# A change to a kernel

A Trainium2 kernel in raw Bass. Each change is traced through the code before it is run; then its result is given, and at the end why.

## The inputs

From the reference program:

~~~python
kernel_name = 'mk_conv_attn_hybrid_d2_conv_nhwc768_r4_42ea50'
~~~

The reference program's inputs, by name, type and shape:

~~~text
x: float32 [8, 16, 16, 192]
L0_conv_n1_w: float32 [192]
L0_conv_n1_b: float32 [192]
L0_conv_qkv_w: float32 [192, 576]
L0_conv_qkv_b: float32 [576]
L0_conv_proj_w: float32 [192, 192]
L0_conv_proj_b: float32 [192]
L0_conv_rel_pos_h: float32 [27, 16]
L0_conv_rel_pos_w: float32 [27, 16]
L0_conv_n2_w: float32 [192]
L0_conv_n2_b: float32 [192]
L0_conv_lin1_w: float32 [192, 768]
L0_conv_lin1_b: float32 [768]
L0_conv_lin2_w: float32 [768, 192]
L0_conv_lin2_b: float32 [192]
L1_attn_W_qkv: float32 [192, 576]
L1_attn_b_qkv: float32 [576]
L1_attn_W_out: float32 [192, 192]
L1_attn_b_out: float32 [192]
L1_ffn_phi: float32 [4, 256, 192]
L1_ffn_w1: float32 [4, 192, 768]
L1_ffn_b1: float32 [4, 768]
L1_ffn_w2: float32 [4, 768, 192]
L1_ffn_b2: float32 [4, 192]
~~~

## The kernel

This version passes the check below. Parts that the changes do not touch are left out, as marked.

~~~python
from contextlib import ExitStack
import concourse.bass as bass
from concourse import mybir
P = 128
F32 = mybir.dt.float32
F32R = mybir.dt.float32r
BF16 = mybir.dt.bfloat16
ALU = mybir.AluOpType
ACT = mybir.ActivationFunctionType
AX = mybir.AxisListType
B, H, W, D = 8, 16, 16, 192
T = H * W
TT = T // P
PAIRS = B // 2
NT = 2 * TT
N = NT * P
R1 = D - P
MLP = 4 * D
MC = MLP // P
WS, NH, HD = 14, 12, 16
G, HG = 3, 4
HP = NH // 2
HALF = WS // 2
QT = HALF * WS
QR = HALF * W
EW = W - WS
EREAL = 2 * H * EW
EPAD = WS * WS - EW * EW
EKEYS = EREAL + EPAD
UH = 2
MAIN = 2 * NH // UH
UNITS = MAIN + NH // UH
OUTS = UNITS // 2
V_BANKS = 7, 6, 5
REL_BANKS = (2, 4, 5, 1), (7, 3, 6, 0)
AH, AD = 3, 64
NE, NS = 4, 256
ST = NE * NS // P
CQ, CK, CV = 0, G * P, 2 * G * P
CL1 = CV + D
CA = CL1 + MLP
CAV = CA + 3 * P
CPHI = CA + 3 * D
CW1 = CPHI + NE * NS
WALL = CW1 + NE * MLP
CHUNK = 256
N1, CQB, CKB, N2, L1B = (2 * G + n for n in (0, 4, 6, 8, 12))
E1B = L1B + MC
NCHUNK = WALL // CHUNK
QKV_CHUNKS = -(-CL1 // CHUNK)
QKV = QKV_CHUNKS * CHUNK
A_CHUNKS = CW1 // CHUNK
L2ROW = 96
VB = 7 * HD
EPS = 1e-5
NEG = -1.0e30
def build(nc, x, xe, wall0, wall1, rel, wp, w2a, w2e, bias_cols, bias_rows, b2r, c_ident, c_keys,
          c_border, c_mask, out):
    with ExitStack() as ctx:
        def sb(name, shape, dt=F32):
            return ctx.enter_context(nc.sbuf_tensor(name, shape, dt))
        def sem(name):
            return ctx.enter_context(nc.semaphore(name))
        xres = sb("xres", [P, B * TT, D])
        ws = sb("ws", [P, 4, CW1], F32R)
        with nc.sbuf_tensor("room", [P, 4 * (WALL - CW1)], F32) as room:
            pass
        wx = sb("wx", [P, 4, WALL - CW1], F32R)
        xs = sb("xs", [P, 3, N + P + 4 * QT], F32R)
        ident = sb("ident", [P, P])
        wproj = sb("wproj", [P, 2, 2, D])
        bcol = sb("bcol", [P, 48])
        brow = sb("brow", [P, 2, D])
        stage = sb("stage", [P, 2, CHUNK])
        st6 = sb("st6", [P, NT + 1, 6])
# ... lines 76 to 78 left out
        xn = sb("xn", [P, NT + 1, 256])
        xt = sb("xt", [P, 2, N + P])
        nm = sb("nm", [P, 2, HG])
        rs = sb("rs", [P, 2, HG])
        cnm = nm.rearrange("p a b -> p (a b)").rearrange("p (a b) -> p a b", b=2)
        AREA = 16640
        area = sb("area", [P, AREA])
        ps = ctx.enter_context(nc.psum_tensor("ps", [P, 8, 512], F32))
        def views(spec):
            got, at = [], 0
            for shape in spec:
                size = 1
                for n in shape:
                    size *= n
                v = area[:, at:at + size]
                if len(shape) == 2:
                    v = v.rearrange("p (a b) -> p a b", b=shape[1])
                elif len(shape) == 3:
                    v = v.rearrange("p (a b c) -> p a b c", b=shape[1], c=shape[2])
                elif len(shape) == 4:
                    v = v.rearrange("p (a b c d) -> p a b c d", b=shape[1], c=shape[2], d=shape[3])
                got.append(v)
                at += size
            assert at <= AREA, at
            return got
# ... lines 104 to 116 left out
        (hT, w2l) = views([(MC, N), (MC, D)])
        CAT = MC * N + MC * D
        (_, cqk, cq2, cv, _, cp, cpt, co) = views([
            (CAT,), (2, 2, N), (2, 2, N), (2 * NT, AH, AD + 1), (376,), (2, 3 * P), (2, 3 * P), (NT, D)])
        CU = 2 * AH
        CUNITS = PAIRS * CU
        (dd, dt_, _, ct, bc, w2x, b2row) = views([
            (2, 2, NE * NS), (4, 2, T), (ST * 2,), (ST, N), (N,), (NE * MC, D), (NE, D)])
        yy = area[:, 0:2 * ST * (D + 1)].rearrange("p (b s d) -> p b s d", b=2, d=D + 1)
        hTd = area[:, 2 * ST * (D + 1):2 * ST * (D + 1) + MC * N].rearrange("p (a b) -> p a b", b=N)
        slots = [ws[:, k, 0:NE * 2 * NS] for k in range(3)]
        dstat = sb("dstat", [P, 5, 2 * ST])
        ncm, csum, rcs = (dstat[:, k, :] for k in range(3))
        pm = dstat[:, 3:5, :].rearrange("p a b -> p (a b)").rearrange("p (n s) -> p n s", s=ST)
        nrm, rrs = sb("nrm", [P, NT]), sb("rrs", [P, NT])
        identb = sb("identb", [P, P], BF16)
        maskb = sb("maskb", [P, P], BF16)
        ot0, ot1 = area[:, AREA - 2 * N:AREA - N], area[:, AREA - N:AREA]
        ld_x, ld_w, ld_c, ld_l2, ld_w2, ld_p, ld_e, ld_q, ld_r = (
            sem(n) for n in ("ld_x", "ld_w", "ld_c", "ld_l2", "ld_w2", "ld_p", "ld_e", "ld_q", "ld_r"))
# ... lines 137 to 140 left out
        ln_mv, ln_rstd, ln_xn, ln_tr, ln_tr_e, ln_xt, ln_xt_e, ln_hi, ln_split = (
            sem(n) for n in ("ln_mv", "ln_rstd", "ln_xn", "ln_tr", "ln_tr_e", "ln_xt", "ln_xt_e", "ln_hi", "ln_split"))
# ... lines 143 to 156 left out
        d_l, d_ra, d_rv, d_rt, d_pm, d_nm, d_bt, d_bc, d_cs, d_ce = (
            sem(n) for n in ("d_l", "d_ra", "d_rv", "d_rt", "d_pm", "d_nm", "d_bt", "d_bc", "d_cs", "d_ce"))
        d_ncm, d_dt, d_rc, d_own, d_dn, d_dtr, d_de, d_da = (
            sem(n) for n in ("d_ncm", "d_dt", "d_rc", "d_own", "d_dn", "d_dtr", "d_de", "d_da"))
        d_st, d_sh, d_ss, d_h, d_gelu, d_y, d_ye, d_o, d_res, stored = (
            sem(n) for n in ("d_st", "d_sh", "d_ss", "d_h", "d_gelu", "d_y", "d_ye", "d_o", "d_res", "stored"))
        mm = nc.tensor.matmul
        def product(out_, wcols, xcols, weights_moving=False):
            x0, x1, x2 = xcols
            c0, c1 = wcols
            w_ = ws[:, :, c0:c1] if c0 < CW1 else wx[:, :, c0 - CW1:c1 - CW1]
            pairs = [(w_[:, 0], x0), (w_[:, 1], x0), (w_[:, 0], x1), (w_[:, 2], x2), (w_[:, 3], x2)]
            for n, (wp_, xp_) in enumerate(pairs):
                l, r = (xp_, wp_) if weights_moving else (wp_, xp_)
                last = mm(out_, l, r, start=n == 0, stop=n == len(pairs) - 1)
            return last
        def xcols(a, b):
            return [xs[:, k, a:b] for k in range(3)]
        def scols(a, b):
            return [s[:, a:b] for s in slots]
        def loop(eng, body):
            with eng.Fori(0, PAIRS - 1) as it:
                body(it, True)
            body(PAIRS - 1, False)
        def unit(u):
            if u < MAIN:
                return QR, 2, 2 * QT, u // HP, u % HP
            return P, 1, EKEYS, None, u - MAIN
        def operands(a):
            return a % 2 * G + a // 2
        from_one = dict(pe=(a_v, a_s, b_y, d_st, d_o, d_y, o_proj), dve=(o_res, b_res, a_on, d_res, d_ye, d_ss),
                        act=(b_gelu, d_gelu, a_pta))
        def start_counts(eng, name):
            for s_ in from_one[name]:
                eng.sem_inc(s_, 1)
        def slot_cols(t, b, h):
            return t.rearrange("p (e b s) -> p e b s", e=NE, b=2)[:, 2 * h:2 * h + 2, b, :]
        gate = [sem(f"gate_{n}") for n in ("pe", "dve", "pool")]
        def gated(eng, n):
            eng.sem_inc(gate[n], 1)
        def position_terms(copy, cols, q):
            got = ps[:, REL_BANKS[cols][q], 0:384].rearrange("p (k a x) -> p a k x", k=4, a=2 * G)
            for r in range(HG):
                rows = slice(64 * (r % 2) + 32 * cols, 64 * (r % 2) + 32 * cols + 32)
                to = qs[rows, r // 2 * 2 * G:(r // 2 + 1) * 2 * G].rearrange("p a (y x) -> p a y x", x=W)
                to = to.rearrange("p a y x -> p a x y") if cols else to
                last = copy(to[:, :, 4 * q:4 * q + 4, :], got[32 * r:32 * r + 32])
            return last
        block = ctx.enter_context(nc.Block())
        @block.sync
        def _(sp):
            sp.dma_start(xres[:, 0:NT, :], x[0:N].rearrange("(t p) d -> p t d", p=P)).then_inc(ld_x, 16)
            sp.dma_start(xedge, xe[0]).then_inc(ld_x, 16)
            for k, wall in enumerate((wall0, wall1)):
                sp.dma_start(first[:, k], wall[:, 0:QKV]).then_inc(ld_q, 16)
            for dst, src in ((ident[:], c_ident), (bcol[:], bias_cols), (brow[:], bias_rows), (kc, c_keys),
                             (kec, c_border), (pt[:, 0, 0, 0:P], c_mask)):
                sp.dma_start(dst, src).then_inc(ld_c, 16)
            sp.wait_ge(setup_pool, 3)
            for r in range(HG):
                q = slice(32 * r, 32 * r + 32)
                sp.dma_start(relt[q, :, q], rel[q]).then_inc(ld_p, 16)
            sp.dma_start(xres[:, NT:, :], x[N:].rearrange("(t p) d -> p t d", p=P)).then_inc(ld_r, 16)
            sp.dma_start(wproj[:], wp).then_inc(ld_r, 16)
            for n in range(1, PAIRS):
                sp.wait_ge(ln_xn, n)
                sp.dma_start(xedge, xe[n]).then_inc(ld_e, 16)
            sp.wait_ge(o_res, 1 + 2 * PAIRS)
            sp.dma_start(w2l, w2a).then_inc(ld_l2, 16)
            sp.wait_ge(o_res, 1 + 4 * PAIRS)
            sp.dma_start(w2x, w2e).then_inc(ld_w2, 16)
            sp.dma_start(b2row, b2r).then_inc(ld_w2, 16)
            for it in range(PAIRS):
                sp.wait_ge(d_res, 1 + NT * (it + 1))
                sp.dma_start(out[it * N:(it + 1) * N].rearrange("(t p) d -> p t d", p=P),
                             xres[:, it * NT:(it + 1) * NT, :]).then_inc(stored, 16)
            sp.wait_ge(stored, 16 * PAIRS)
        @block.gpsimd
        def _(pool):
            nc.gpsimd.memset(mhalf[:], -0.5).then_inc(setup_pool, 1)
            pool.wait_ge(setup_pool, 1)
            nc.gpsimd.memset(ot1[R1:P, :], 1.0).then_inc(setup_pool, 1)
            pool.wait_ge(setup_pool, 2)
            nc.gpsimd.memset(relt.rearrange("p a b -> p (a b)"), 0.0).then_inc(setup_pool, 1)
            pool.wait_ge(setup_pool, 3)
            def norm_scale(f, tiles, k):
                pool.wait_ge(ln_mv, f + 1)
                gated(pool, 2)
                nc.gpsimd.tensor_scalar(rstd[:, 0:tiles], mv[:, 0:tiles, 1], EPS, 1.0, ALU.add, ALU.mult)\
                    .then_inc(pool_own, 1)
                pool.wait_ge(pool_own, k)
                nc.gpsimd.tensor_tensor(rstd[:, 0:tiles], rstd[:, 0:tiles], mhalf[:, 0:tiles], ALU.pow)\
                    .then_inc(ln_rstd, 1)
            def split_chunk(c, k, experts=False, final=False):
                pool.wait_ge(ld_w, (c - QKV_CHUNKS) * 32 + 32)
                gated(pool, 2)
                to, cols = ws, bass.ds(c * CHUNK, CHUNK)
                if experts:
                    to, cols = wx, bass.ds(c * CHUNK - CW1, CHUNK)
                nc.gpsimd.tensor_copy(to[:, 0, cols], stage[:, 0, :]).then_inc(pool_own, 1)
                nc.gpsimd.tensor_copy(to[:, 2, cols], stage[:, 1, :]).then_inc(pool_own, 1)
                pool.wait_ge(pool_own, k + 2)
                nc.gpsimd.tensor_tensor(to[:, 1, cols], stage[:, 0, :], to[:, 0, cols].bitcast(F32), ALU.subtract)\
                    .then_inc(pool_own, 1)
                nc.gpsimd.tensor_tensor(to[:, 3, cols], stage[:, 1, :], to[:, 2, cols].bitcast(F32), ALU.subtract)\
                    .then_inc(pool_own, 1)
                pool.wait_ge(pool_own, k + 4)
                pool.sem_inc(w_split, 1)
                if final:
                    return
                cols2 = bass.ds((c + 1) * CHUNK, CHUNK)
                pool.dma_start(stage[:, 0, :], wall0[:, cols2]).then_inc(ld_w, 16)
                pool.dma_start(stage[:, 1, :], wall1[:, cols2]).then_inc(ld_w, 16)
# ... lines 270 to 275 left out
            assert per * (PAIRS - 1) == rest
            def body(it, nxt, chunks):
                n = 4 * per + 1
                base = it * n + k0
# ... lines 280 to 292 left out
                nc.gpsimd.tensor_copy(kef[:, :, 0:WS * EW].rearrange("p a (y x) -> p a y x", x=EW),
                                      kf[:, :, 0:WS * W].rearrange("p a (y x) -> p a y x", x=W)[:, :, :, WS:W])\
                                          .then_inc(a_kae, 1)
                nc.gpsimd.tensor_copy(kef[:, :, EREAL // 2:EREAL], kf[:, :, WS * W:T]).then_inc(a_kae, 1)
                pool.wait_ge(a_qa, it * 4 + 4)
                pool.wait_ge(a_qw, it * 4 + 4)
                gated(pool, 2)
                nc.gpsimd.tensor_copy(qb[:, :, 0:EREAL // 2].rearrange("p a (y x) -> p a y x", x=EW),
                                      qs.rearrange("p a (y x) -> p a y x", x=W)[:, :, :, WS:W]).then_inc(a_qb, 1)
                nc.gpsimd.tensor_copy(qb[:, :, EREAL // 2:EREAL], qs[:, :, WS * W:T]).then_inc(a_qb, 1)
                if nxt:
                    norm_scale(it + 1, NT + 1, base + 1)
# ... lines 305 to 311 left out
            def dispatch_combine(n):
                for s in range(ST):
                    pool.wait_ge(d_rc, n * ST + s + 1)
                    nc.gpsimd.tensor_tensor(dt_[:, s % 4], dt_[:, s % 4],
                                            rcs[:, 2 * s:2 * s + 2].unsqueeze(2).broadcast_to([P, 2, T]), ALU.mult)\
                        .then_inc(d_dn, 1)
                pool.wait_ge(d_bc, n + 1)
                for s in range(ST):
                    nc.gpsimd.tensor_tensor(ct[:, s, :], ct[:, s, :], bc, ALU.add).then_inc(d_cs, 1)
            for ph in range(1, 4):
                for n in range(PAIRS):
                    if ph == 3 and n:
                        dispatch_combine(n - 1)
                    k1 += 1
                    norm_scale(4 * ph + n, NT, k1)
                    upto = min(NCHUNK, A_CHUNKS + max(0, 4 * ph + n - 4) + 2 * max(0, 4 * ph + n - 8))
                    if ph == 1 and n == 1:
                        pool.wait_ge(o_res, 1 + 2 * PAIRS)
                    while chunk < upto:
                        split_chunk(chunk, k1, experts=chunk >= A_CHUNKS, final=chunk == NCHUNK - 1)
                        k1 += 4
                        chunk += 1
            dispatch_combine(PAIRS - 1)
        @block.vector
        def _(dve):
            V = nc.vector
            start_counts(dve, "dve")
            def tiles_of(n, tiles):
                return [xres[:, n * NT + j, :] for j in range(NT)] + ([xedge] if tiles > NT else [])
            def front_norm(f, n, tiles, used=()):
                front_stats(f, n, tiles)
                front_scale(f, n, tiles, range(tiles), used)
            def front_stats(f, n, tiles):
                xt_ = tiles_of(n, tiles)
                if tiles > NT:
                    dve.wait_ge(ld_e, 16 * n)
                for j in range(tiles):
                    last = V.bn_stats(st6[:, j, :], xt_[j])
                last.then_inc(dve_own, 1)
                dve.wait_ge(dve_own, f + 1)
                gated(dve, 1)
                for j in range(tiles):
                    last = V.bn_aggr(mv[:, j, :], st6[:, j, :])
                last.then_inc(ln_mv, 1)
            def front_scale(f, n, tiles, js, used=()):
                xt_ = tiles_of(n, tiles)
                if js[0] == 0:
                    dve.wait_ge(ln_rstd, f + 1)
                    dve.wait_ge(ln_tr, 2 * f)
                    for s_, v_ in used:
                        dve.wait_ge(s_, v_)
                for j in js:
                    V.tensor_scalar(xn[:, j, 0:D], xt_[j], mv[:, j, 0:1], rstd[:, j:j + 1], ALU.subtract, ALU.mult)
                    last = V.tensor_scalar(xn[:, j, D:256], xt_[j][:, P:D], mv[:, j, 0:1], rstd[:, j:j + 1],
                                           ALU.subtract, ALU.mult)
                if js[-1] == tiles - 1:
                    last.then_inc(ln_xn, 1)
            def front_split(f, tiles, *used, parts=(0, 1, 2)):
                c = tiles * P
                if 0 in parts:
                    dve.wait_ge(ln_xt, 2 * f + 2)
                    if tiles > NT:
                        dve.wait_ge(ln_xt_e, f + 1)
                    for s_, v_ in used:
                        dve.wait_ge(s_, v_)
                    V.tensor_copy(xs[:, 0, 0:c], xt[:, 0, 0:c])
                    V.tensor_copy(xs[:, 2, 0:c], xt[:, 1, 0:c]).then_inc(ln_hi, 1)
                if 1 in parts:
                    dve.wait_ge(ln_hi, f + 1)
                    V.tensor_tensor(xs[:, 1, 0:c], xt[:, 0, 0:c], xs[:, 0, 0:c].bitcast(F32), ALU.subtract)
                if 2 in parts:
                    V.tensor_tensor(xs[R1:P, 2, 0:c], xt[R1:P, 1, 0:c], xs[R1:P, 2, 0:c].bitcast(F32), ALU.subtract)\
                        .then_inc(ln_split, 1)
            def residual(it, banks, ready, n0, done):
                for b in range(2):
                    dve.wait_ge(ready, 2 * n0 + b + 2)
                    rows = xres[:, bass.ds(it * NT + 2 * b, 2), :]
                    V.tensor_tensor(rows, ps[:, banks[b], 0:2 * D].rearrange("p (t d) -> p t d", d=D), rows,
                                    ALU.add).then_inc(done, 1)
            def heads(v_):
                return v_.rearrange("p a (b c) -> p a b c", c=HD)[:, :, 0:5:4, :]
            dve.wait_ge(ld_x, 32)
# ... lines 394 to 436 left out
                def sums(d):
                    dve.wait_ge(a_o, it * OUTS + d + 1)
                    n = 2 * QR if 2 * d < MAIN else P
                    V.reciprocal(den[:, d % 2, 0:n], ps[:, 6 + d % 2, 0:n]).then_inc(a_own, 1)
# ... lines 441 to 486 left out
            def body_b(it, nxt):
                front_norm(it + (PAIRS + 1), it + 1 if nxt else 0, NT)
                front_split(it + (PAIRS + 1), NT, (b_h, MC * it + MC))
                residual(it, (4, 5), b_y, it, b_res)
# ... lines 491 to 493 left out
            def front_low(f, used):
                for s_, v_ in used:
                    dve.wait_ge(s_, v_)
                dve.wait_ge(ln_xt, 2 * f + 1)
                V.tensor_tensor(xs[:, 1, 0:N], ps[:, 7, :], xs[:, 0, 0:N].bitcast(F32), ALU.subtract).then_inc(ln_hi, 1)
                dve.wait_ge(ln_xt, 2 * f + 2)
                V.tensor_tensor(xs[R1:P, 2, 0:N], ps[R1:P, 6, :], xs[R1:P, 2, 0:N].bitcast(F32), ALU.subtract)\
                    .then_inc(ln_split, 1)
            def values_out(j, b, bank):
                dve.wait_ge(c_v, 2 * j + b + 1)
                for t in range(2):
                    last = V.tensor_tensor(cv[:, j % 2 * NT + 2 * b + t, :, 0:AD],
                                           ps[:, bank, t * D:t * D + D].rearrange("p (h c) -> p h c", c=AD),
                                           brow[:, 1, :].rearrange("p (h c) -> p h c", c=AD), ALU.add)
                last.then_inc(c_ve, 1)
            def maxima(w):
                dve.wait_ge(c_s, w + 1)
                if w >= 4:
                    dve.wait_ge(c_p, w - 3)
                V.reduce_max(cnm[:, w % 4, 0:1], ps[:, w % 3, 0:P], AX.X, negate=True)
                V.reduce_max(cnm[:, w % 4, 1:2], ps[:, w % 3, P:3 * P], AX.X, negate=True).then_inc(c_nm, 1)
            def normal(w):
                it, u = divmod(w, CU)
                b, h = divmod(u, AH)
                dve.wait_ge(c_o, w + 1)
                if it and h == 0:
                    dve.wait_ge(o_tr, 2 * it + b - 1)
                po = ps[:, 5, 0:2 * (AD + 1)].rearrange("p (t c) -> p t c", c=AD + 1)
                V.reciprocal(rs[:, w % 2, 0:2], po[:, :, AD]).then_inc(c_own, 1)
                dve.wait_ge(c_own, w + 1)
                V.tensor_tensor(co[:, 2 * b:2 * b + 2, AD * h:AD * h + AD], po[:, :, 0:AD],
                                rs[:, w % 2, 0:2].unsqueeze(2).broadcast_to([P, 2, AD]), ALU.mult).then_inc(c_on, 1)
            def image_residual(it, b):
                dve.wait_ge(o_proj, 2 * (PAIRS + it) + b + 2)
                rows = xres[:, it * NT + 2 * b:it * NT + 2 * b + 2, :]
                V.tensor_tensor(rows, ps[:, 7, 0:2 * D].rearrange("p (t d) -> p t d", d=D), rows, ALU.add)\
                    .then_inc(o_res, 1)
            def front_of(j):
                return 2 * PAIRS + j, j % PAIRS, NT
# ... lines 533 to 558 left out
            def body_d(it, nxt):
                for s in range(ST + 5):
                    if s < ST:
                        if s % 2:
                            dve.wait_ge(d_l, it * ST + s + 1)
                            V.tensor_copy(ct[:, s, :], ps[:, s % 4, :]).then_inc(d_rv, 1)
                        dve.wait_ge(d_rv if s % 2 else d_ra, it * 4 + s // 2 + 1)
                        V.tensor_reduce(ncm[:, 2 * s:2 * s + 2], ct[:, s, :].rearrange("p (b t) -> p b t", b=2),
                                        AX.X, ALU.max, negate=True).then_inc(d_ncm, 1)
                    if 2 <= s < ST + 2:
                        v = s - 2
# ... lines 570 to 572 left out
                        V.tensor_reduce(pm[:, :, v], ps[:, 4 + v % 2, :].rearrange("p (n c) -> p n c", c=P),
                                        AX.X, ALU.max).then_inc(d_pm, 1)
                    if s == ST + 1:
                        dve.wait_ge(d_pm, it * ST + ST)
                        V.tensor_reduce(nrm[:], pm, AX.X, ALU.max, negate=True).then_inc(d_nm, 1)
                    if s >= 5 and s % 2 == 0:
                        dve.wait_ge(d_dtr, it * ST + s - 4)
                        V.tensor_copy(dd[:, :, :, (s - 5) * P:(s - 4) * P],
                                      ps[:, 7, :].rearrange("p (b j c) -> p b j c", b=2, c=P)).then_inc(d_de, 1)
                dve.wait_ge(d_bt, it + 1)
                V.tensor_copy(bc, ps[:, 4, :]).then_inc(d_bc, 1)
                for h in range(2):
                    for b in range(2):
                        dve.wait_ge(d_sh, it * 4 + 2 * h + b + 1)
                        bank = 4 * h + 2 * b
                        V.tensor_tensor(slot_cols(slots[1], b, h), ps[:, bank, :].rearrange("p (e s) -> p e s", e=2),
                                        slot_cols(slots[0], b, h).bitcast(F32), ALU.subtract)
                        V.tensor_tensor(slot_cols(slots[2], b, h)[R1:P],
                                        ps[R1:P, bank + 1, :].rearrange("p (e s) -> p e s", e=2),
                                        slot_cols(slots[2], b, h)[R1:P].bitcast(F32), ALU.subtract).then_inc(d_ss, 1)
                if nxt:
                    front_norm(it + (3 * PAIRS + 1), it + 1, NT, [(d_st, 1 + 4 * it + 4)])
                for e in range(NE):
                    for b in range(2):
                        dve.wait_ge(d_y, 1 + it * 2 * NE + 2 * e + b + 1)
                        if e + b == 0:
                            V.memset(yy[:, :, :, D:D + 1], 1.0)
                        V.tensor_tensor(yy[:, b, 2 * e:2 * e + 2, 0:D],
                                        ps[:, 4 + b, 0:2 * D].rearrange("p (s d) -> p s d", d=D),
                                        b2row[:, e, :].unsqueeze(1).broadcast_to([P, 2, D]), ALU.add).then_inc(d_ye, 1)
                    if nxt and e == 3:
                        front_split(it + (3 * PAIRS + 1), NT, (d_l, ST * it + ST))
                for k in range(2):
                    dve.wait_ge(d_o, 1 + it * 2 + k + 1)
                    po = ps[:, 6 + k, 0:2 * (D + 1)].rearrange("p (t c) -> p t c", c=D + 1)
                    V.reciprocal(rrs[:, 2 * k:2 * k + 2], po[:, :, D]).then_inc(d_own, 1)
                    dve.wait_ge(d_own, it * 2 + k + 1)
                    for t in range(2):
                        xt_ = xres[:, it * NT + 2 * k + t, :]
                        V.scalar_tensor_tensor(xt_, po[:, t, 0:D], rrs[:, 2 * k + t:2 * k + t + 1], xt_,
                                               ALU.mult, ALU.add).then_inc(d_res, 1)
            loop(dve, body_d)
        @block.scalar
        def _(act):
            A = nc.scalar
            start_counts(act, "act")
            def front_turned(f, tiles, affine):
                for k in range(3 if tiles > NT else 2):
                    front_turned_part(f, affine, k)
            def front_turned_part(f, affine, k):
                def norm(k):
                    if not affine:
                        return {}
                    return dict(scale=bcol[:, affine + k:affine + k + 1], bias=bcol[:, affine + 2 + k:affine + 3 + k])
                if k == 0:
                    act.wait_ge(ln_split, f)
                if k < 2:
                    act.wait_ge(ln_tr, 2 * f + k + 1)
                    A.activation(xt[:, k, 0:N], ps[:, 7, :], ACT.Identity, **norm(k)).then_inc(ln_xt, 1)
                else:
                    act.wait_ge(ln_tr_e, f + 1)
                    for k in range(2):
                        last = A.activation(xt[:, k, N:N + P], ps[:, 7, k * P:k * P + P], ACT.Identity, **norm(k))
                    last.then_inc(ln_xt_e, 1)
# ... lines 637 to 654 left out
            last.then_inc(setup_act, 1)
            def body_a(it, nxt):
                for g in range(G):
                    act.wait_ge(a_q, it * G + g + 1)
# ... lines 659 to 695 left out
            def body_b(it, nxt):
                act.wait_ge(b_y, 1 + it * 2)
                for m in range(MC):
                    act.wait_ge(b_h, it * MC + m + 1)
                    A.activation(hT[:, m, :], ps[:, m % 4, :], ACT.Gelu, bias=bcol[:, L1B + m:L1B + m + 1])\
                        .then_inc(b_gelu, 1)
                front_turned(it + (PAIRS + 1), NT, N2 if nxt else 0)
# ... lines 703 to 718 left out
            def exponentials(w):
                act.wait_ge(c_nm, w + 1)
                if w >= 2:
                    act.wait_ge(c_t, w - 1)
                A.activation(cp[:, w % 2, 0:P], ps[:, w % 3, 0:P], ACT.Exp, bias=cnm[:, w % 4, 0:1])
                A.activation(cp[:, w % 2, P:3 * P], ps[:, w % 3, P:3 * P], ACT.Exp, bias=cnm[:, w % 4, 1:2])\
                    .then_inc(c_p, 1)
            def turned_out(w):
                act.wait_ge(c_t, w + 1)
                if w >= 2:
                    act.wait_ge(c_o, w - 1)
                A.activation(cpt[:, w % 2, :], ps[:, 3 + w % 2, 0:3 * P], ACT.Copy).then_inc(c_pt, 1)
            def front_high(f, k, last_v):
                if k == 0:
                    act.wait_ge(c_v, last_v)
                act.wait_ge(ln_tr, 2 * f + k + 1)
                A.activation(xs[:, 2 * k, 0:N], ps[:, 7 - k, :], ACT.Copy).then_inc(ln_xt, 1)
            def image_out(it, b):
                act.wait_ge(o_tr, 2 * it + b + 1)
                if it:
                    act.wait_ge(o_proj, 2 * (PAIRS + it - 1) + b + 2)
                A.activation(ot0[:, T * b:T * b + T], ps[:, 7, 0:T], ACT.Copy)
                A.activation(ot1[0:R1, T * b:T * b + T], ps[0:R1, 7, T:2 * T], ACT.Copy).then_inc(o_ta, 1)
# ... lines 742 to 763 left out
            def body_d(it, nxt):
                for s in range(ST + 4):
                    if s < ST and s % 2 == 0:
                        act.wait_ge(d_l, it * ST + s + 1)
                        A.activation(ct[:, s, :], ps[:, s % 4, :], ACT.Copy).then_inc(d_ra, 1)
                    if 1 <= s <= ST:
                        v = s - 1
# ... lines 771 to 783 left out
                for h in range(2):
                    for b in range(2):
                        act.wait_ge(d_st, 1 + it * 4 + 2 * h + b + 1)
                        bank = 4 * h + 2 * b
                        A.activation(slot_cols(slots[0], b, h), ps[:, bank, :].rearrange("p (e s) -> p e s", e=2), ACT.Copy)
                        A.activation(slot_cols(slots[2], b, h), ps[:, bank + 1, :].rearrange("p (e s) -> p e s", e=2),
                                     ACT.Copy).then_inc(d_sh, 1)
                for e in range(NE):
                    if nxt and e in (1, 2):
                        front_turned_part(it + (3 * PAIRS + 1), 0, e - 1)
                    act.wait_ge(d_y, 1 + it * 2 * NE + 2 * e)
                    for m in range(MC):
                        act.wait_ge(d_h, it * NE * MC + e * MC + m + 1)
                        A.activation(hTd[:, m, :], ps[:, (e * MC + m) % 4, :], ACT.Gelu_apprx_tanh,
                                     bias=bcol[:, E1B + e * MC + m:E1B + e * MC + m + 1]).then_inc(d_gelu, 1)
                for s in range(ST):
                    act.wait_ge(d_cs, it * ST + s + 1)
                    A.activation(ct[:, s, :], ct[:, s, :], ACT.Exp).then_inc(d_ce, 1)
            loop(act, body_d)
        @block.tensor
        def _(pe):
            tr = nc.tensor.transpose
            start_counts(pe, "pe")
            def front_turn(f, tiles):
                for k in range(3 if tiles > NT else 2):
                    front_turn_part(f, k)
            def front_turn_part(f, k, *free):
                if k == 0:
                    pe.wait_ge(ln_xn, f + 1)
                    for s_, v_ in free:
                        pe.wait_ge(s_, v_)
                pe.wait_ge(ln_xt, 2 * f + k)
                if k < 2:
                    for j in range(NT):
                        last = tr(ps[:, 7, j * P:j * P + P], xn[:, j, k * P:k * P + P], ident[:])
                    last.then_inc(ln_tr, 1)
                else:
                    for k in range(2):
                        last = tr(ps[:, 7, k * P:k * P + P], xn[:, NT, k * P:k * P + P], ident[:])
                    last.then_inc(ln_tr_e, 1)
# ... lines 824 to 828 left out
            def scores_full(u, i, h):
                for t in range(2):
                    for k in range(UH):
                        q = slice(64 * k, 64 * k + 64)
                        keys = ka[q, operands(h), i, :].rearrange("p (y x) -> p y x", x=W)[:, 0:WS, 0:WS]
                        last = mm(ps[0:QR, UH * (u % 2) + k, 2 * QT * t:2 * QT * t + 2 * QT],
                                  qs[q, 2 * operands(h) + i, QR * t:QR * t + QR], keys, start=True, stop=True)
                return last
            def scores_border(u, h):
                for i in range(2):
                    for k in range(UH):
                        q = slice(64 * k, 64 * k + 64)
                        last = mm(ps[64 * i:64 * i + 64, UH * (u % 2) + k, 0:EKEYS],
                                  qb[q, 2 * operands(h) + i, :], kae[q, operands(h), i, :], start=True, stop=True)
                return last
# ... lines 844 to 859 left out
            def queries(g):
                product(ps[:, g, :], (CQ + g * P, CQ + g * P + P), xcols(0, N)).then_inc(a_q, 1)
# ... lines 862 to 945 left out
            def project(which, banks):
                for j in range(NT):
                    dst = ps[:, banks[j // 2], (j % 2) * D:(j % 2) * D + D]
                    mm(dst, ot0[:, j * P:j * P + P], wproj[:, which, 0, :], start=True, stop=False)
                    last = mm(dst, ot1[0:R1 + 1, j * P:j * P + P], wproj[0:R1 + 1, which, 1, :], start=False, stop=True)
                    if j % 2:
                        last.then_inc(o_proj, 1)
# ... lines 953 to 983 left out
            def keys(j, k, bank):
                product(ps[:, bank, :], (CA + k * P, CA + k * P + P), xcols(0, N)).then_inc(c_qk, 1)
            def image_values(b, bank):
                for t in range(2):
                    at = (2 * b + t) * P
                    last = product(ps[:, bank, t * D:t * D + D], (CAV, CAV + D), xcols(at, at + P), True)
                last.then_inc(c_v, 1)
# ... lines 991 to 1008 left out
            def turning(w):
                if w < 2:
                    pe.wait_ge(c_ve, w + 1)
                else:
                    pe.wait_ge(c_pt, w - 1)
                pe.wait_ge(c_p, w + 1)
                for k in range(3):
                    last = tr(ps[:, 3 + w % 2, k * P:k * P + P], cp[:, w % 2, k * P:k * P + P], ident[:])
                last.then_inc(c_t, 1)
# ... lines 1018 to 1030 left out
            def image_turn(it, b):
                pe.wait_ge(c_on, CU * it + AH * b + AH)
                for t in range(2):
                    tr(ps[:, 7, t * P:t * P + P], co[:, 2 * b + t, 0:P], ident[:])
                for t in range(2):
                    last = tr(ps[0:R1, 7, T + t * P:T + t * P + P], co[:, 2 * b + t, P:D], ident[:])
                last.then_inc(o_tr, 1)
            def image_project(it, b):
                pe.wait_ge(o_ta, 2 * it + b + 1)
                for j in (2 * b, 2 * b + 1):
                    dst = ps[:, 7, (j % 2) * D:(j % 2) * D + D]
                    mm(dst, ot0[:, j * P:j * P + P], wproj[:, 1, 0, :], start=True, stop=False)
                    last = mm(dst, ot1[0:R1 + 1, j * P:j * P + P], wproj[0:R1 + 1, 1, 1, :], start=False, stop=True)
                last.then_inc(o_proj, 1)
            def next_turn(f, k):
                for n in range(NT):
                    last = tr(ps[:, 7 - k, n * P:n * P + P], xn[:, n, k * P:k * P + P], ident[:])
                last.then_inc(ln_tr, 1)
# ... lines 1049 to 1111 left out
            def body_d(it, nxt):
                pe.wait_ge(ln_split, it + (3 * PAIRS + 1))
                def to_slots(b, h):
                    for part in range(2):
                        for j in range(2):
                            last = mm(ps[:, 4 * h + 2 * b + part, :], xn[:, 2 * b + j, part * P:part * P + P],
                                      dd[:, b, j, 512 * h:512 * h + 512], start=j == 0, stop=j == 1)
                    last.then_inc(d_st, 1)
                for s in range(ST + 4):
                    if s < ST:
                        if s >= 4:
                            pe.wait_ge(d_rv if s % 2 else d_ra, it * 4 + s // 2 - 1)
                        product(ps[:, s % 4, :], (CPHI + s * P, CPHI + s * P + P), xcols(0, N)).then_inc(d_l, 1)
                    if 1 <= s <= ST:
                        v = s - 1
# ... lines 1127 to 1154 left out
                pe.wait_ge(d_bc, it + 1)
                pe.wait_ge(d_de, it * 4 + 4)
                pe.wait_ge(d_da, it * 4 + 4)
                gated(pe, 0)
                for b in range(2):
                    to_slots(b, 1)
                pe.wait_ge(ld_w2, 32)
                pe.wait_ge(w_split, NCHUNK - QKV_CHUNKS)
                pe.wait_ge(d_ss, 1 + it * 4 + 2)
                for e in range(NE):
                    for m in range(MC):
                        if e == 0 and m == 2:
                            pe.wait_ge(d_ss, 1 + it * 4 + 4)
                        pe.wait_ge(d_gelu, 1 + it * NE * MC + max(0, e * MC + m - 3))
                        product(ps[:, (e * MC + m) % 4, :], (CW1 + (e * MC + m) * P, CW1 + (e * MC + m) * P + P),
                                scols(512 * e, 512 * e + 512)).then_inc(d_h, 1)
                    pe.wait_ge(d_gelu, 1 + it * NE * MC + e * MC + MC - 1)
                    pe.wait_ge(d_ye, 1 + it * 2 * NE + 2 * e)
                    for b in range(2):
                        for s in range(2):
                            for m in range(MC):
                                if b + s == 0 and m == MC - 1:
                                    pe.wait_ge(d_gelu, 1 + it * NE * MC + e * MC + MC)
                                last = mm(ps[:, 4 + b, s * D:s * D + D], hTd[:, m, b * T + s * P:b * T + s * P + P],
                                          w2x[:, e * MC + m, :], start=m == 0, stop=m == MC - 1)
                        last.then_inc(d_y, 1)
                    if nxt and e < 2:
                        front_turn_part(it + (3 * PAIRS + 1), e)
                pe.wait_ge(d_ye, 1 + it * 2 * NE + 2 * NE - 2)
                for n in range(NT):
                    for s in range(ST):
                        if n == 0:
                            pe.wait_ge(d_ce, it * ST + s + 1)
                        if n == 0 and s == ST - 2:
                            pe.wait_ge(d_ye, 1 + it * 2 * NE + 2 * NE)
                        last = mm(ps[:, 6 + n // 2, (n % 2) * (D + 1):(n % 2 + 1) * (D + 1)], ct[:, s, n * P:n * P + P],
                                  yy[:, n // 2, s, :], start=s == 0, stop=s == ST - 1)
                    if n % 2:
                        last.then_inc(d_o, 1)
            loop(pe, body_d)
INPUTS = ("x", "xe", "wall0", "wall1", "rel", "wp", "w2a", "w2e", "bias_cols", "bias_rows", "b2r", "c_ident", "c_keys",
# ... lines 1196 to 1203 left out
    def spread(w):
        out = np.zeros((w.shape[0], G, HG, 32), f)
        out[..., 0:HD] = w.reshape(-1, G, HG, HD)
        return out.reshape(w.shape[0], G * P)
# ... lines 1208 to 1237 left out
    def key(y, xx, y0=0, y1=0, x0=0, x1=0):
        got = np.zeros((2, 64), f)
        got[:, HD + y % WS] = got[:, 32 + HD + xx % WS] = 1
        got[:, 30], got[:, 31], got[:, 62], got[:, 63] = y0 * NEG, y1 * NEG, x0 * NEG, x1 * NEG
        return got.reshape(P)
    def real(y, xx):
        if y < WS and xx < WS:
            return key(y, xx)
        return key(y, xx, y0=y >= WS, y1=y < WS, x0=xx >= WS, x1=xx < WS)
# ... lines 1247 to 1256 left out
        w2e=v["f_w2"].reshape(NE * MC, P, D).transpose(1, 0, 2), bias_cols=cols,
# ... lines 1258 to 1261 left out
def kernel(**inputs):
    import concourse.bacc as bacc
    from concourse.bass_utils import run_bass_kernel_spmd
    laid = lay_out(inputs)
    nc = bacc.Bacc("TRN2", target_bir_lowering=False, num_devices=1)
    args = {k: nc.dram_tensor("in_" + k, laid[k].shape, F32, kind="ExternalInput").ap() for k in INPUTS}
    out = nc.dram_tensor("out", (B * T, D), F32, kind="ExternalOutput").ap()
    build(nc, **args, out=out)
    r = run_bass_kernel_spmd(nc, [{"in_" + k: laid[k] for k in INPUTS}], core_ids=[0])
    return r.results[0]["out"].reshape(B, H, W, D)
~~~

## The check

Each version is built for the chip and then run in the instruction-level simulator with its race detector on. The run must end, and the outputs must be finite and agree with the reference within bounds. A version can fail by a data race, a semaphore race, a deadlock, NaN or inf, wrong values, a read of memory that it has not written, or a refusal by the build. The simulator fills memory that was never written with NaN and refuses most reads of bytes that still belong to an earlier tile.

## Change 1, to the kernel above

~~~diff
--- before.py
+++ after.py
@@ -66,6 +66,8 @@
         with nc.sbuf_tensor("room", [P, 4 * (WALL - CW1)], F32) as room:
             pass
         wx = sb("wx", [P, 4, WALL - CW1], F32R)
+        with nc.sbuf_tensor("xplain", [P, 3, N + P + 4 * QT], F32) as xplain:
+            pass
         xs = sb("xs", [P, 3, N + P + 4 * QT], F32R)
         ident = sb("ident", [P, P])
         wproj = sb("wproj", [P, 2, 2, D])
@@ -82,7 +84,9 @@
         rs = sb("rs", [P, 2, HG])
         cnm = nm.rearrange("p a b -> p (a b)").rearrange("p (a b) -> p a b", b=2)
         AREA = 16640
-        area = sb("area", [P, AREA])
+        with nc.sbuf_tensor("area", [P, AREA], F32) as area:
+            pass
+        rounded = sb("rounded", [P, AREA], F32R)
         ps = ctx.enter_context(nc.psum_tensor("ps", [P, 8, 512], F32))
         def views(spec):
             got, at = [], 0
@@ -120,10 +124,17 @@
             (CAT,), (2, 2, N), (2, 2, N), (2 * NT, AH, AD + 1), (376,), (2, 3 * P), (2, 3 * P), (NT, D)])
         CU = 2 * AH
         CUNITS = PAIRS * CU
-        (dd, dt_, _, ct, bc, w2x, b2row) = views([
+        (dd, dt_, _, ct, bc, _, b2row) = views([
             (2, 2, NE * NS), (4, 2, T), (ST * 2,), (ST, N), (N,), (NE * MC, D), (NE, D)])
         yy = area[:, 0:2 * ST * (D + 1)].rearrange("p (b s d) -> p b s d", b=2, d=D + 1)
-        hTd = area[:, 2 * ST * (D + 1):2 * ST * (D + 1) + MC * N].rearrange("p (a b) -> p a b", b=N)
+        hh = rounded[:, 2 * ST * (D + 1):2 * ST * (D + 1) + MC * N].rearrange("p (a b) -> p a b", b=N)
+        W2AT = 4 * NE * NS + 8 * T + 2 * ST + ST * N + N
+        hf = [xplain[:, k, N:2 * N] for k in range(3)]
+        w2f, w2s = (v_[:, W2AT:W2AT + NE * MC * D].rearrange("p (e m h d) -> p e m h d", e=2, m=MC, h=2) for v_ in (area, rounded))
+        def low(m):
+            if m < 4:
+                return ws[:, 3, m * N:m * N + N].rearrange("p (b t) -> p b t", b=2)
+            return ws[:, 2 * m - 8:2 * m - 6, NE * 2 * NS:NE * 2 * NS + T]
         slots = [ws[:, k, 0:NE * 2 * NS] for k in range(3)]
         dstat = sb("dstat", [P, 5, 2 * ST])
         ncm, csum, rcs = (dstat[:, k, :] for k in range(3))
@@ -160,6 +171,8 @@
             sem(n) for n in ("d_ncm", "d_dt", "d_rc", "d_own", "d_dn", "d_dtr", "d_de", "d_da"))
         d_st, d_sh, d_ss, d_h, d_gelu, d_y, d_ye, d_o, d_res, stored = (
             sem(n) for n in ("d_st", "d_sh", "d_ss", "d_h", "d_gelu", "d_y", "d_ye", "d_o", "d_res", "stored"))
+        d_hh, d_hl, d_yo, ld_b2, w2_hi, w2_lo = (
+            sem(n) for n in ("d_hh", "d_hl", "d_yo", "ld_b2", "w2_hi", "w2_lo"))
         mm = nc.tensor.matmul
         def product(out_, wcols, xcols, weights_moving=False):
             x0, x1, x2 = xcols
@@ -224,9 +237,16 @@
             sp.wait_ge(o_res, 1 + 2 * PAIRS)
             sp.dma_start(w2l, w2a).then_inc(ld_l2, 16)
             sp.wait_ge(o_res, 1 + 4 * PAIRS)
-            sp.dma_start(w2x, w2e).then_inc(ld_w2, 16)
-            sp.dma_start(b2row, b2r).then_inc(ld_w2, 16)
+            sp.dma_start(b2row, b2r).then_inc(ld_b2, 16)
+            def raw_w2(k):
+                if k >= 2:
+                    sp.wait_ge(d_y, 1 + 4 * (k - 1))
+                sp.dma_start(w2f[:, k % 2, :, 1, :], w2e[:, k % NE * MC:k % NE * MC + MC, :]).then_inc(ld_w2, 16)
+            for k in range(2):
+                raw_w2(k)
             for it in range(PAIRS):
+                for k in range(NE * it + 2, min(NE * it + 6, NE * PAIRS)):
+                    raw_w2(k)
                 sp.wait_ge(d_res, 1 + NT * (it + 1))
                 sp.dma_start(out[it * N:(it + 1) * N].rearrange("(t p) d -> p t d", p=P),
                              xres[:, it * NT:(it + 1) * NT, :]).then_inc(stored, 16)
@@ -318,6 +338,12 @@
                 pool.wait_ge(d_bc, n + 1)
                 for s in range(ST):
                     nc.gpsimd.tensor_tensor(ct[:, s, :], ct[:, s, :], bc, ALU.add).then_inc(d_cs, 1)
+            def split_w2(k):
+                pool.wait_ge(ld_w2, 16 * (k + 1))
+                hi, lo = w2s[:, k % 2, :, 0, :], w2f[:, k % 2, :, 1, :]
+                nc.gpsimd.tensor_copy(hi, lo).then_inc(w2_hi, 1)
+                pool.wait_ge(w2_hi, k + 1)
+                nc.gpsimd.tensor_tensor(w2s[:, k % 2, :, 1, :], lo, hi.bitcast(F32), ALU.subtract).then_inc(w2_lo, 1)
             for ph in range(1, 4):
                 for n in range(PAIRS):
                     if ph == 3 and n:
@@ -331,11 +357,17 @@
                         split_chunk(chunk, k1, experts=chunk >= A_CHUNKS, final=chunk == NCHUNK - 1)
                         k1 += 4
                         chunk += 1
+                    if ph == 3:
+                        for k in range(max(0, NE * n - 2), NE * n + 2):
+                            split_w2(k)
             dispatch_combine(PAIRS - 1)
+            for k in range(NE * PAIRS - 2, NE * PAIRS):
+                split_w2(k)
         @block.vector
         def _(dve):
             V = nc.vector
             start_counts(dve, "dve")
+            dve.sem_inc(d_hl, 3)
             def tiles_of(n, tiles):
                 return [xres[:, n * NT + j, :] for j in range(NT)] + ([xedge] if tiles > NT else [])
             def front_norm(f, n, tiles, used=()):
@@ -590,16 +622,31 @@
                         V.tensor_tensor(slot_cols(slots[2], b, h)[R1:P],
                                         ps[R1:P, bank + 1, :].rearrange("p (e s) -> p e s", e=2),
                                         slot_cols(slots[2], b, h)[R1:P].bitcast(F32), ALU.subtract).then_inc(d_ss, 1)
+                front = it + (3 * PAIRS + 1), it + 1, NT
                 if nxt:
-                    front_norm(it + (3 * PAIRS + 1), it + 1, NT, [(d_st, 1 + 4 * it + 4)])
+                    front_stats(*front)
                 for e in range(NE):
-                    for b in range(2):
-                        dve.wait_ge(d_y, 1 + it * 2 * NE + 2 * e + b + 1)
-                        if e + b == 0:
-                            V.memset(yy[:, :, :, D:D + 1], 1.0)
-                        V.tensor_tensor(yy[:, b, 2 * e:2 * e + 2, 0:D],
-                                        ps[:, 4 + b, 0:2 * D].rearrange("p (s d) -> p s d", d=D),
-                                        b2row[:, e, :].unsqueeze(1).broadcast_to([P, 2, D]), ALU.add).then_inc(d_ye, 1)
+                    for m in range(MC):
+                        n = it * NE * MC + e * MC + m
+                        dve.wait_ge(d_gelu, 1 + n + 1)
+                        if m == 0:
+                            dve.wait_ge(d_y, 1 + it * 4 * NE + 4 * e)
+                        f_ = hf[(e * MC + m) % 3].rearrange("p (b t) -> p b t", b=2)
+                        h_ = hh[:, m, :].rearrange("p (b t) -> p b t", b=2)
+                        V.tensor_copy(h_, f_).then_inc(d_hh, 1)
+                        dve.wait_ge(d_hh, n + 1)
+                        V.tensor_tensor(low(m), f_, h_.bitcast(F32), ALU.subtract).then_inc(d_hl, 1)
+                    if e == 0:
+                        dve.wait_ge(ld_b2, 16)
+                        V.memset(yy[:, :, :, D:D + 1], 1.0)
+                    for g in range(4):
+                        dve.wait_ge(d_y, 1 + it * 4 * NE + 4 * e + g + 1)
+                        y_ = yy[:, g // 2, 2 * e + g % 2, 0:D]
+                        V.tensor_tensor(y_, ps[:, 4 + g % 2, 0:D], b2row[:, e, :], ALU.add).then_inc(d_yo, 1)
+                        dve.wait_ge(d_yo, it * 4 * NE + 4 * e + g + 1)
+                        V.tensor_tensor(y_, ps[:, 4 + g % 2, D:2 * D], y_, ALU.add).then_inc(d_ye, 1)
+                    if nxt and e < 2:
+                        front_scale(*front, range(2 * e, 2 * e + 2), [(d_st, 1 + 4 * it + 4)])
                     if nxt and e == 3:
                         front_split(it + (3 * PAIRS + 1), NT, (d_l, ST * it + ST))
                 for k in range(2):
@@ -789,13 +836,15 @@
                         A.activation(slot_cols(slots[2], b, h), ps[:, bank + 1, :].rearrange("p (e s) -> p e s", e=2),
                                      ACT.Copy).then_inc(d_sh, 1)
                 for e in range(NE):
-                    if nxt and e in (1, 2):
-                        front_turned_part(it + (3 * PAIRS + 1), 0, e - 1)
-                    act.wait_ge(d_y, 1 + it * 2 * NE + 2 * e)
                     for m in range(MC):
+                        if nxt and e == 3 and m == 2:
+                            front_turned_part(it + (3 * PAIRS + 1), 0, 0)
                         act.wait_ge(d_h, it * NE * MC + e * MC + m + 1)
-                        A.activation(hTd[:, m, :], ps[:, (e * MC + m) % 4, :], ACT.Gelu_apprx_tanh,
+                        act.wait_ge(d_hl, it * NE * MC + e * MC + m + 1)
+                        A.activation(hf[(e * MC + m) % 3], ps[:, (e * MC + m) % 4, :], ACT.Gelu_apprx_tanh,
                                      bias=bcol[:, E1B + e * MC + m:E1B + e * MC + m + 1]).then_inc(d_gelu, 1)
+                if nxt:
+                    front_turned_part(it + (3 * PAIRS + 1), 0, 1)
                 for s in range(ST):
                     act.wait_ge(d_cs, it * ST + s + 1)
                     A.activation(ct[:, s, :], ct[:, s, :], ACT.Exp).then_inc(d_ce, 1)
@@ -1158,35 +1207,53 @@
                 gated(pe, 0)
                 for b in range(2):
                     to_slots(b, 1)
-                pe.wait_ge(ld_w2, 32)
                 pe.wait_ge(w_split, NCHUNK - QKV_CHUNKS)
                 pe.wait_ge(d_ss, 1 + it * 4 + 2)
+                def hidden(e, m):
+                    if e == 0 and m == 2:
+                        pe.wait_ge(d_ss, 1 + it * 4 + 4)
+                    pe.wait_ge(d_gelu, 1 + it * NE * MC + max(0, e * MC + m - 3))
+                    product(ps[:, (e * MC + m) % 4, :], (CW1 + (e * MC + m) * P, CW1 + (e * MC + m) * P + P),
+                            scols(512 * e, 512 * e + 512)).then_inc(d_h, 1)
+                def outputs(e, g):
+                    b, s = g // 2, g % 2
+                    if 4 * e + g >= 2:
+                        pe.wait_ge(d_ye, 1 + it * 4 * NE + 4 * e + g - 1)
+                    to = ps[:, 4 + s, 0:2 * D]
+                    for m, part in ((0, 0), (0, 1), (1, 0), (1, 1), (2, 0), (2, 1), (3, 0), (3, 1), (4, 0), (4, 1), (5, 1), (5, 0)):
+                        if part == 0:
+                            if g == 0:
+                                pe.wait_ge(d_hh, it * NE * MC + e * MC + m + 1)
+                                gated(pe, 0)
+                            last = mm(to, hh[:, m, b * T + s * P:b * T + s * P + P],
+                                      w2s[:, e % 2, m].rearrange("p h d -> p (h d)"), start=m == 0, stop=m == MC - 1)
+                        else:
+                            if g == 0:
+                                pe.wait_ge(d_hl, 3 + it * NE * MC + e * MC + m + 1)
+                                gated(pe, 0)
+                            mm(to[:, 0:D], low(m)[:, b, s * P:s * P + P], w2s[:, e % 2, m, 0, :], start=False, stop=False)
+                    last.then_inc(d_y, 1)
                 for e in range(NE):
-                    for m in range(MC):
-                        if e == 0 and m == 2:
-                            pe.wait_ge(d_ss, 1 + it * 4 + 4)
-                        pe.wait_ge(d_gelu, 1 + it * NE * MC + max(0, e * MC + m - 3))
-                        product(ps[:, (e * MC + m) % 4, :], (CW1 + (e * MC + m) * P, CW1 + (e * MC + m) * P + P),
-                                scols(512 * e, 512 * e + 512)).then_inc(d_h, 1)
-                    pe.wait_ge(d_gelu, 1 + it * NE * MC + e * MC + MC - 1)
-                    pe.wait_ge(d_ye, 1 + it * 2 * NE + 2 * e)
-                    for b in range(2):
-                        for s in range(2):
-                            for m in range(MC):
-                                if b + s == 0 and m == MC - 1:
-                                    pe.wait_ge(d_gelu, 1 + it * NE * MC + e * MC + MC)
-                                last = mm(ps[:, 4 + b, s * D:s * D + D], hTd[:, m, b * T + s * P:b * T + s * P + P],
-                                          w2x[:, e * MC + m, :], start=m == 0, stop=m == MC - 1)
-                        last.then_inc(d_y, 1)
-                    if nxt and e < 2:
-                        front_turn_part(it + (3 * PAIRS + 1), e)
-                pe.wait_ge(d_ye, 1 + it * 2 * NE + 2 * NE - 2)
+                    for m in range(2 if e else 0, MC):
+                        hidden(e, m)
+                    if e + 1 < NE:
+                        for m in range(2):
+                            hidden(e + 1, m)
+                    pe.wait_ge(w2_lo, it * NE + e + 1)
+                    gated(pe, 0)
+                    for g in range(4):
+                        outputs(e, g)
+                    if nxt and e >= 2:
+                        front_turn_part(it + (3 * PAIRS + 1), e - 2)
+                pe.wait_ge(d_ye, 1 + it * 4 * NE + 4 * NE - 4)
                 for n in range(NT):
                     for s in range(ST):
                         if n == 0:
                             pe.wait_ge(d_ce, it * ST + s + 1)
                         if n == 0 and s == ST - 2:
-                            pe.wait_ge(d_ye, 1 + it * 2 * NE + 2 * NE)
+                            pe.wait_ge(d_ye, 1 + it * 4 * NE + 4 * NE)
+                        if nxt and n == 2 and s == 0:
+                            pe.wait_ge(ln_xt, 2 * (it + (3 * PAIRS + 1)) + 2)
                         last = mm(ps[:, 6 + n // 2, (n % 2) * (D + 1):(n % 2 + 1) * (D + 1)], ct[:, s, n * P:n * P + P],
                                   yy[:, n // 2, s, :], start=s == 0, stop=s == ST - 1)
                     if n % 2:
~~~

### Trace

1. Hunks in order.
- `xplain`: an F32 tensor freed at once, so `xs` (F32R) should take its bytes.
- `area` is freed at once; `rounded` (F32R) should take its bytes.
- Views: `w2x` is dropped; `hh` replaces `hTd`; new `hf` (three slots in `xplain`), `w2f`/`w2s` (two expert slots), `low(m)` in `ws`.
- New semaphores `d_hh, d_hl, d_yo, ld_b2, w2_hi, w2_lo`.
- SP: `b2row` moves to `ld_b2`; 16 `raw_w2` DMAs on `ld_w2`, waits on `d_y`.
- Pool: `split_w2` waits on `ld_w2`, writes the high and low halves.
- DVE: `d_hl` starts at 3; gelu output is split; `yy` is built in four groups; the front norm is spread out.
- ACT: gelu goes to `hf`; the `d_y` wait becomes a `d_hl` wait; front parts move.
- PE: `hidden`, `outputs`, banks 4 and 5, new `d_y`/`d_ye` counts, a new `ln_xt` wait.

2. Constants: T=256, NT=4, N=512, MC=6, NE=4, ST=8, D=192, PAIRS=4, QT=98. CL1=768+192=960, CA=1728, CPHI=2304, CW1=3328. Freed aliases add no space, provided the allocator reuses the address as with `room`/`wx`.

3. Bounds. W2AT = 4096+2048+16+4096+512 = 10768, the old start of `w2x`; its length 4608 = 2·6·2·192, ending at 15376, where `b2row` starts. `hf` covers columns 512:1024 of a row of 512+128+392 = 1032; the phase-d front uses `xs[:, k, 0:512]`, so they are disjoint. `low(0..3)` is `ws[:, 3, 0:2048]`; `low(4)` is `ws[:, 0:2, 2048:2304]` and `low(5)` is `ws[:, 2:4, 2048:2304]`. All end at or below CPHI=2304 and avoid `slots` (`ws[:, 0:3, 0:2048]`). Everything fits.

4. New count of `d_y`. It starts at 1 (`from_one`). `outputs` ends in `last.then_inc(d_y, 1)` and runs for g in 0..3, so each global expert k adds 4: after expert j, `d_y` = 1+4(j+1). `raw_w2(k)` overwrites slot k%2, last read by expert k−2, and waits for `1 + 4 * (k - 1)`, which is exactly the value after expert k−2. For k=2 this is 5, for k=15 it is 57. The slot reuse against PE is closed. Pool's read of the same bytes in `split_w2(k-2)` precedes `w2_lo`, which PE awaits before expert k−2's outputs.

5. First loads. SP passes `o_res ≥ 17`, then runs `for k in range(2): raw_w2(k)`. For k<2 there is no wait, so DMA 0 (into `w2f[:, 0, :, 1, :]`) and DMA 1 (into `w2f[:, 1, :, 1, :]`) are issued back to back, both with `.then_inc(ld_w2, 16)`.

6. Who waits on them? With ph=3, n=0, `range(max(0, -2), 2)` gives `split_w2(0)` and `split_w2(1)`. `split_w2(0)` waits with `pool.wait_ge(ld_w2, 16 * (k + 1))`, that is `ld_w2 ≥ 16`, and then copies `w2f[:, 0, :, 1, :]`. Does 16 mean that DMA 0 has landed? The Trainium skill, "DMA: Bandwidth & Descriptors", states that each DMA engine posts its own +1, that HWDGE completion is not FIFO per issuing engine, and that with two DMAs in flight on one semaphore the wait for the first count can be filled by the second DMA's early completions. Both transfers span 128 partitions, so a mix such as 8+8 meets the wait. No line between the two `dma_start` calls orders DMA 1 after the wait at 16. The old code waited `pe.wait_ge(ld_w2, 32)`, the full count of its two DMAs; that line is removed. The wait at 16 can be met by different increments, and it is the first use of `ld_w2`.

7. Later loads. `raw_w2(2)` needs `d_y ≥ 5`, which needs expert 0 and `w2_lo ≥ 1` only, so it follows `split_w2(0)`. Is Pool's wait at 32 in `split_w2(1)` ordered before DMA 2's issue? `w2_lo ≥ 1` is posted by `split_w2(0)`, before that wait, so DMA 2 is not ordered after it. DMA 1 and DMA 2 can likewise share the count of 32 in principle, and the same pattern repeats for each k. These cases come after the one in step 6.

8. Deadlock check, trip 0. Pool order: `split_w2(0,1)`, `dispatch_combine(0)`, `norm_scale(13)`, chunks, `split_w2(2..5)`. `norm_scale(13)` needs `ln_mv ≥ 14` from `front_stats`, issued by DVE before the expert loop. DVE's `front_scale` after e=0 needs `ln_rstd ≥ 14`, available then. `split_w2(2)` needs DMA 2 (expert 0 done); `split_w2(4)` needs expert 2, which needs `w2_lo ≥ 3`; `split_w2(5)` needs expert 3 done. SP issues k=2..5 before waiting on `d_res`. PE waits `w_split ≥ NCHUNK - QKV_CHUNKS` in trip 0: NCHUNK=6400/256=25, A_CHUNKS=13, and at ph=3, n=0 `upto` = min(25, 13+8+8) = 25, so all chunks are done before `split_w2(0)`. No cycle shows. On the last trip, `split_w2(14,15)` follow `dispatch_combine(3)`, and SP's range for it=3 is 14..15.

9. Early `hidden(e+1, 0..1)`. ACT at step n waits `d_hl ≥ n+1`; with the start of 3 this means DVE finished step n−3, the previous user of `hf[n%3]`. For e=1: ACT steps 6 and 7 need DVE steps 3 and 4, which are free of expert 0's outputs. DVE step 6 waits `d_y ≥ 5` before overwriting `hh[:, 0]` and `low(0)`. PE's `hidden(1, 2)`, n=8, waits `d_gelu ≥ 6`, meaning five gelus (steps 0..4), and bank 0 was last read by step 4. These close.

10. Banks 4 and 5. Group G=4e+g reuses the bank of G−2. PE waits `d_ye ≥ 1 + G - 1` = G, so G−1 groups (0..G−2) are evacuated, both reads included through the `d_yo` chain. Accumulation: only (0,0) has `start`, writing all 384 columns; the part-1 matmuls add onto 0:192. One group is open per bank.

11. Bank 7. `front_turn_part(…, 0)` after e=2 is read by ACT at e=3, m=2; part 1 waits on `ln_xt ≥ 2f+1`; the combine at n=2 waits `ln_xt ≥ 2f+2` before writing bank 7. DVE's `front_split` needs `ln_xt ≥ 2f+2`, which ACT gives after its last gelu and PE's part 1, issued after expert 3's outputs. DVE reaches the split only after evacuating e=3, so there is no cycle.

12. Operands: `hh`, `low`, `w2s` are F32R and written by engines under their F32R names before PE reads them; the DMA destination `w2f` is F32, so no cast is needed. Pool touches no PSUM, and each DVE add has one PSUM input. `split_w2` reads `w2f` low and writes `w2s` low on the same bytes, elementwise. The first halves of `body_d` are left out, so `dd` against `hh` and `yy` cannot be traced there.

13. Weighing. Space, bounds, counts and accumulation close, and no deadlock appears. The fault met first is `pool.wait_ge(ld_w2, 16)` in `split_w2(0)`, with two unordered DMAs incrementing `ld_w2`; the ambiguity exists on every schedule. The stale read of `w2f` is only its possible consequence. The forecast is a semaphore race at the start of the last phase.

Verdict before the run: it fails with a semaphore race (chance of passing: 10 in 100).

### Result

The version failed with a semaphore race.

~~~text
SemaphoreRace: Pool (I-523) waits for semaphore $104 ld_w2 >= 16, which can be met by SP (I-79) (incremented it to 16) and also by SP (I-80) (incremented it to 32): on hardware the wait may pass after either.
~~~

## Trying a fix

Step 6 of the trace found this fault. SP (I-79) is `raw_w2(0)` and SP (I-80) is `raw_w2(1)`; Pool (I-523) is the `ld_w2 >= 16` wait of `split_w2(0)`. Step 7 names the same slip for later k. Each load must be issued only after every earlier count is complete.

~~~diff
--- before.py
+++ after.py
@@ -242,4 +242,6 @@
                 if k >= 2:
                     sp.wait_ge(d_y, 1 + 4 * (k - 1))
+                if k:
+                    sp.wait_ge(ld_w2, 16 * k)
                 sp.dma_start(w2f[:, k % 2, :, 1, :], w2e[:, k % NE * MC:k % NE * MC + MC, :]).then_inc(ld_w2, 16)
             for k in range(2):
~~~

Load k now starts only when loads 0 to k-1 have posted all 16*k counts, so its increments are ordered after those that Pool's wait at 16*k counts. This covers all 16 loads with no new semaphore or space. SP waits only on its own issued DMAs, which need no later event, so no cycle is added. The remaining risk is a second fault hidden behind this one, chiefly in the new overlays or the left-out parts of `body_d`. Chance of passing: 77 in 100.

The patched version passed the check.

The run confirms that this wait ends the race, in the simulator only, since the patched version was not run on a chip. The patch cures the fault but adds more order than needed: load 1 no longer overlaps load 0. "Each load must be issued only after every earlier count is complete" is too strong: a load may instead be ordered after Pool's wait, or count on its slot's own semaphore.

## Why change 1 failed

For a wait for at least a count, a further increment is safe once it is ordered after the wait or after the increments that the wait counted. The Trainium skill, "DMA: Bandwidth & Descriptors", gives the ground: the engines of a DMA post their counts separately. Before the change, PE waited for the full total of both DMAs. A chip could be harmed too: that page reports stale partitions measured on trn2 under this pattern, so Pool could split weights not yet landed.

The trace in hindsight. Step 6 decided it, and its reading holds. Step 7's claim that DMA 2 is not ordered after the wait at 32 is not established and is likely false: Pool posts `d_dn` in `dispatch_combine(0)` after `split_w2(1)`, and the waits on `d_dn` lie in lines left out, which probably place expert 0, and so DMA 2, behind that wait. For the same reason its last words, that the pattern repeats for each k, are likely false for k = 6, 10 and 14, the third load of each later trip: `split_w2(k - 1)` comes before the `dispatch_combine` of that trip. The pattern does show one load after DMA 2: in the failing version no printed line orders DMA 3 (`d_y >= 9`) after the wait at 48 in `split_w2(2)`. The patched version covers it, because DMA 3 waits for `ld_w2 >= 48` itself.

Step 2 rested on a guess that the allocator reuses freed addresses, and step 12 left `dd` against `hh` and `yy` untraced because those lines are left out. The patched version adds only one wait on SP, so its pass settles these two doubts and steps 8 to 11 for the simulator, with that wait in place.

To carry over. When one large load is replaced by prefetched loads into alternating slots, check whether two DMAs can be in flight on one semaphore while a consumer waits for less than their full total. Either give each in-flight slot its own semaphore, with the next load into that slot ordered after the wait for the previous one, or keep the shared semaphore and order each load after the consumer's wait for the earlier loads, or after those loads have completed; either order on the shared semaphore gives up their overlap.
